# A change to a kernel

A Trainium2 kernel in raw Bass. Each change is traced through the code before it is run; then its result is given, and at the end why.

## The inputs

From the reference program:

~~~python
kernel_name = 'mk_cond_seq_d2_seqx_r8_66cf1c'
~~~

The reference program's inputs, by name, type and shape:

~~~text
x: float32 [32, 128, 128]
cond_256: float32 [32, 32]
fside_BxS_0: float32 [32, 128]
L0_cond_norm_w: float32 [128, 32]
L0_cond_up_w: float32 [1024, 128]
L0_cond_down_w: float32 [128, 512]
L1_cond_W_t1: float32 [128, 32]
L1_cond_b_t1: float32 [128]
L1_cond_W_t2: float32 [128, 128]
L1_cond_b_t2: float32 [128]
L1_cond_W_c: float32 [768, 128]
L1_cond_b_c: float32 [768]
L1_cond_W_qkv: float32 [384, 128]
L1_cond_b_qkv: float32 [384]
L1_cond_W_o: float32 [128, 128]
L1_cond_b_o: float32 [128]
L1_cond_W_f1: float32 [512, 128]
L1_cond_b_f1: float32 [512]
L1_cond_W_f2: float32 [128, 512]
L1_cond_b_f2: float32 [128]
~~~

## The kernel

This version passes the check below. Parts that the changes do not touch are left out, as marked.

~~~python
from contextlib import ExitStack
import numpy as np
import concourse.bass as bass
from concourse import mybir
F32 = mybir.dt.float32
BF16 = mybir.dt.bfloat16
ALU = mybir.AluOpType
ACT = mybir.ActivationFunctionType
X_AXIS = mybir.AxisListType.X
P = 128
B = 32
D = 128
C = 32
FF = 512
FC = FF // P
NH = 16
DH = D // NH
GRP = 4
GT = GRP * P
NG = B // GRP
# ... lines 21 to 30 left out
LATE = dict(cw=6 * D, b_c=6, wq=D, wk=D, wv=D, wo=D, f1=FF, f2=FF, b_q=1, b_k=1, b_v=1, b_o=1,
            b_f1=FC, b_f2=1)
def columns(widths):
    at, out = 0, {}
# ... lines 35 to 40 left out
class Count:
    def __init__(self, eng, i, width):
        self.eng, self.i, self.width, self.kept = eng, i, width, {}
        self.static = isinstance(i, int)
    def at(self, c, times=1, plus=0, now=False):
        by, add = self.width * times, c * times + plus
        if self.static:
            return by * self.i + add
        if (by, add) not in self.kept:
            self.kept[by, add] = self.eng.snap(self.i * by + add)
            if now:
                self.eng.to_reg(self.kept[by, add])
        return self.kept[by, add]
    def per(self, width):
        other = Count(self.eng, self.i, width)
        other.kept = self.kept
        return other
    def live(self, c, total):
        return not self.static or 0 <= self.width * self.i + c < total
def passes(eng, width, first, last, total, body):
    for i in range(first):
        body(Count(eng, i, width))
    with eng.Fori(first, last) as i:
        body(Count(eng, i, width))
    for i in range(last, total):
        body(Count(eng, i, width))
def build(nc, x, early, late, cond, out):
    x_d = x.rearrange("b t d -> t b d")
    out_d = out.rearrange("b t d -> t b d")
    with ExitStack() as ctx:
        def sb(name, shape, dt=F32):
            return ctx.enter_context(nc.sbuf_tensor(name, shape, dt))
        def sem(name):
            return ctx.enter_context(nc.semaphore(name))
        def sems(name, n):
            return [sem(f"{name}{k}") for k in range(n)]
        x_tok = sb("x_tok", [P, B * D])
# ... lines 78 to 83 left out
        def wl(name):
            a, b = LATE_AT[name]
            return w_late[:, a:b]
        eye = we("eye")
        eye_b = sb("eye_b", [P, P], BF16)
        ones = sb("ones", [P, P])
        scale0 = sb("scale0", [D, B])
# ... lines 91 to 93 left out
        mods = sb("mods", [D, 6, B])
# ... lines 95 to 103 left out
        half = sb("half", [P, B])
        rstd0 = sb("rstd0", [P, B])
        round_c, zero_c, eps_c = sb("round_c", [P, 1]), sb("zero_c", [P, 1]), sb("eps_c", [P, 1])
        xn0 = sb("xn0", [P, 2, D])
        h0T = sb("h0T", [D, 2, P])
        gate = sb("gate", [P, 2, FF])
        hid = sb("hid", [P, 2, FF])
        amax = sb("amax", [P, 4])
        qstep = sb("qstep", [P, 4])
        qscale = sb("qscale", [P, 4])
        ystep = sb("ystep", [P, 4])
        hrnd = sb("hrnd", [P, 2, FF])
        hint = sb("hint", [P, 2, FF], BF16)
        hintT = sb("hintT", [P, 2, FC, P], BF16)
        stats = sb("stats", [P, GRP, 6])
# ... lines 119 to 124 stand in the diff
        q_f = sb("q_f", [D, GT])
        k_f = sb("k_f", [D, GT])
        q_rest = sb("q_rest", [D, GT])
        k_rest = sb("k_rest", [D, GT])
        q_part = sb("q_part", [D, 3, GT], BF16)
        k_part = sb("k_part", [D, 3, GT], BF16)
        q_st = [sb(f"q_st{n}", [64, NH, GT], BF16) for n in range(2)]
        k_st = [sb(f"k_st{n}", [64, NH, GT], BF16) for n in range(2)]
# ... lines 133 to 141 left out
        oT = sb("oT", [D, B * P])
        projT = sb("projT", [D, GRP, P])
        g_act = sb("g_act", [P, FC, GT])
        yT = sb("yT", [D, GRP, P])
        out_t = sb("out_t", [P, GRP, D])
        psum = ctx.enter_context(nc.psum_tensor("psum", [P, 8, 512], F32))
        def bank(n):
            return psum[:, n, :]
        x_loaded, early_loaded, late_loaded, cond_loaded = sem("x_loaded"), sem("early_loaded"), sem("late_loaded"), sem("cond_loaded")
        const_set, half_set, eye_b_set, kv_const_set = sem("const_set"), sem("half_set"), sem("eye_b_set"), sem("kv_const_set")
        scale0_mm, scale0_set, t1_mm, t1_set, t2_mm, t2_set, c_set, mods_mm, mods_set = (
            sem(n) for n in ("scale0_mm", "scale0_set", "t1_mm", "t1_set", "t2_mm", "t2_set", "c_set", "mods_mm", "mods_set"))
# ... lines 154 to 163 stand in the diff
            sem("b_" + n) for n in ("m1", "mrest", "m2", "m", "mT_mm", "mT", "m_stacked", "oraw", "o4", "oinv", "otok", "oT_mm", "oT"))
        c_proj_mm, c_proj, c_res_mm, c_x2, c_stats, c_mv, c_var, c_rstd, c_xc, c_xn, c_xT, c_h2T, c_f2_mm, c_yT, c_y_mm, c_out, stored = (
            sem("c_" + n) for n in ("proj_mm", "proj", "res_mm", "x2", "stats", "mv", "var", "rstd", "xc", "xn", "xT", "h2T", "f2_mm", "yT", "y_mm", "out", "stored"))
        c_f1_mm, c_gelu = sems("c_f1_mm", FC), sems("c_gelu", FC)
        block = ctx.enter_context(nc.Block())
        def mm(o, w, m, start=True, stop=True):
            return nc.tensor.matmul(o, w, m, start=start, stop=stop)
        def tile_cols(t, off, n=1):
            return t[:, off:off + n * D] if isinstance(off, int) else t[:, bass.ds(off, n * D)]
        def col(t, c):
            return t[:, c:c + 1] if isinstance(c, int) else t[:, bass.ds(c, 1)]
        @block.sync
        def _(sp):
            sp.dma_start(w_cond[:, :], cond).then_inc(cond_loaded, 16)
            for g in range(0, NG, 2):
                sp.dma_start(x_tok[:, g * GT:(g + 2) * GT], x_d[:, g * GRP:(g + 2) * GRP, :]).then_inc(x_loaded, 16)
            sp.dma_start(w_late[:, :], late).then_inc(late_loaded, 16)
            def stack_q(g, rows):
                for r in rows:
                    sp.dma_start(q_st[g % 2][DH * r:DH * r + DH, :, :], q_part[:, Q_PART[r], :]).then_inc(q_stacked, 16)
            def stack_k(g, rows):
                for r in rows:
                    sp.dma_start(k_st[g % 2][DH * r:DH * r + DH, :, :], k_part[:, K_PART[r], :]).then_inc(k_stacked, 16)
            def attention(t):
                two = t.per(2)
                for j in range(8):
# ... lines 190 to 199 left out
                    if j % 4 == 3:
                        send_max()
                        if stacks:
                            ready, exps_done = two.at(g + 1, now=True), t.at(b + 1, now=True)
                            sp.wait_ge(g_q0, ready)
# ... lines 205 to 207 left out
                    elif j % 4 == 0:
                        if stacks:
                            ready = two.at(g + 1, now=True)
                            sp.wait_ge(g_q_split, ready)
                            stack_q(g, [3])
                        send_max()
                        if stacks:
                            stack_q(g, [4, 5])
                            sp.wait_ge(g_k0, ready)
                            stack_k(g, [0, 3, 5])
                    elif j % 4 == 1:
                        if stacks:
                            ready = two.at(g + 1, now=True)
                            sp.wait_ge(g_k_split, ready)
# ... lines 222 to 228 left out
            passes(sp, 8, 2, 4, 5, attention)
            def store(t):
                if t.live(-3, NG):
                    g = t.at(-3, GRP, now=True)
                    sp.wait_ge(c_out, t.at(-2))
                    dst = out_d[:, g:g + GRP, :] if t.static else out_d[:, bass.ds(g, GRP), :]
                    sp.dma_start(dst, out_t[:, :, :]).then_inc(stored, 16)
            passes(sp, 1, 4, 8, NG + 3, store)
            sp.wait_ge(stored, 16 * NG)
        @block.tensor
        def _(pe):
            pe.wait_ge(cond_loaded, 16)
            mm(bank(0)[:, 0:B], w_cond[:, B:B + D], w_cond[:, 0:B]).then_inc(scale0_mm, 1)
            mm(bank(1)[:, 0:B], w_cond[:, B + D:B + 2 * D], w_cond[:, 0:B]).then_inc(t1_mm, 1)
            pe.wait_ge(const_set, 1)
            pe.wait_ge(wabs_set, 1)
            mm(bank(2)[:, 0:1], ones[:, :], w_abs[:, :]).then_inc(wabs_mm, 1)
            pe.wait_ge(t1_set, 1)
            mm(bank(3)[:, 0:B], we("t2"), t1[:, :]).then_inc(t2_mm, 1)
# ... lines 248 to 253 left out
            pe.wait_ge(late_loaded, 16)
            for n in range(6):
                last = mm(bank(5)[:, n * B:(n + 1) * B], wl("cw")[:, n * D:(n + 1) * D], c_act[:, :])
            last.then_inc(mods_mm, 1)
            pe.wait_ge(mods_set, 6)
            pe.wait_ge(wternT_set, 1)
            pe.wait_ge(scale0_set, 1)
# ... lines 261 to 300 stand in the diff
                    qh, kh = qs[0:k_rows, q * HQ + h, t0:t0 + P], ks[0:k_rows, q * HQ + h, t0:t0 + P]
                    w, m = (qh, kh) if k_rows == K_MAX else (kh, qh)
                    last = mm(bank(base + q % 2)[:, h * P:(h + 1) * P], w, m)
                last.then_inc(sem_, 1)
            def attention(t):
                two = t.per(2)
                for j in range(8):
# ... lines 308 to 313 stand in the diff
                        if q == 0:
                            pe.wait_ge(m_stacked, t.at(b + 1, 16))
                        if q >= 2:
# ... lines 317 to 320 left out
                    def max_pass(q):
                        if not pre:
                            return
                        if q == 0 and j % 4 == 2:
                            pe.wait_ge(q_stacked, two.at(g, 16 * len(Q_PART)))
                            pe.wait_ge(k_stacked, two.at(g, 16 * len(K_PART)))
                        if q >= 2:
                            pe.wait_ge(b_max[q - 2], t.at(pb + 1))
                        elif t.live(pb - 1, B):
                            pe.wait_ge(b_max[q + 2], t.at(pb))
                        scores(pb % 8, q, b_s[q], K_MAX, 0)
                    def weigh(q):
# ... lines 333 to 335 left out
                        if q == 0 and j % 4 == 0:
                            pe.wait_ge(g_v, two.at(g - 1))
                        for r in range(HQ):
                            last = mm(bank(4)[VW * r:VW * (r + 1), q * P:(q + 1) * P],
                                      v_aug[:, g % 2, b % 4, q * HQ + r, :], probs[:, q, r, :])
                        last.then_inc(b_av[q], 1)
                    def to_tokens(c):
                        pe.wait_ge(b_oraw, t.at(c + 1))
                        for s in range(NQ):
                            last = nc.tensor.transpose(bank(5)[:, s * P:(s + 1) * P], o_raw[:, s, :], eye)
                        last.then_inc(b_o4, 1)
                    def to_features(c):
                        pe.wait_ge(b_otok, t.at(c + 1))
                        nc.tensor.transpose(bank(7)[:, 0:P], o_tok[:, :, :, :].rearrange("p a b c -> p (a b c)"), eye).then_inc(b_oT_mm, 1)
# ... lines 350 to 356 left out
                        pe.wait_ge(b_m, t.at(b + 2))
                    exp_pass(2)
                    if t.live(b + 1, B):
# ... lines 360 to 369 stand in the diff
                        pe.wait_ge(g_k, two.at(g))
                        for s in range(GRP):
# ... lines 372 to 384 stand in the diff
                    max_pass(3)
                    if t.live(b - 1, B):
                        if t.live(b + 1, B):
# ... lines 388 to 391 left out
                    if t.static and t.i == B // 8 and j == 7:
# ... lines 393 to 395 left out
            passes(pe, 8, 2, 4, 5, attention)
            pe.wait_ge(b_oT, B)
            def mlp(t):
                def up(f):
                    if t.live(-2, NG):
# ... lines 401 to 404 left out
                        elif t.live(-3, NG):
                            pe.wait_ge(c_gelu[f + 2], t.at(-2))
                        mm(bank(2 + f % 2), wl("f1")[:, f * P:(f + 1) * P], h2T).then_inc(c_f1_mm[f], 1)
                h2T = h1T[:, :, :]
                if t.live(0, NG):
                    if t.live(-1, NG):
                        pe.wait_ge(c_proj, t.at(0))
                    mm(bank(0), wl("wo"), tile_cols(oT, t.at(0, GT), GRP)).then_inc(c_proj_mm, 1)
                up(0)
                up(1)
                if t.live(0, NG):
# ... lines 416 to 418 left out
                    for s in range(GRP):
                        last = nc.tensor.transpose(bank(1)[:, s * P:(s + 1) * P], projT[:, s, :], eye)
# ... lines 421 to 423 left out
                if t.live(-1, NG):
                    pe.wait_ge(c_xn, t.at(0))
                    for s in range(GRP):
                        last = nc.tensor.transpose(bank(4)[:, s * P:(s + 1) * P], xn[:, s, :], eye)
                    last.then_inc(c_xT, 1)
                if t.live(-3, NG):
# ... lines 430 to 432 left out
                    for s in range(GRP):
                        last = nc.tensor.transpose(bank(6)[:, s * P:(s + 1) * P], yT[:, s, :], eye)
                    last.then_inc(c_y_mm, 1)
                if t.live(-2, NG):
                    if t.live(-3, NG):
                        pe.wait_ge(c_yT, t.at(-2))
                    for f in range(FC):
                        pe.wait_ge(c_gelu[f], t.at(-1))
                        last = mm(bank(5), wl("f2")[:, f * D:(f + 1) * D], g_act[:, f, :], f == 0, f == FC - 1)
                    last.then_inc(c_f2_mm, 1)
            passes(pe, 1, 4, 8, NG + 3, mlp)
        @block.scalar
        def _(act):
# ... lines 446 to 448 left out
            nc.scalar.activation(t1[:, :], bank(1)[:, 0:B], ACT.Silu, bias=we("b_t1")).then_inc(t1_set, 1)
            act.wait_ge(t2_set, 1)
            nc.scalar.activation(c_act[:, :], t2[:, :], ACT.Silu).then_inc(c_set, 1)
            act.wait_ge(x_loaded, 16 * (NG // 2))
            with act.Fori(0, B // 2) as i:
                nc.scalar.activation(tile_cols(oT, i * D), tile_cols(x_tok, i * D), ACT.Square,
# ... lines 455 to 482 stand in the diff
                    b = j - 8
                    on = t.live(b, B)
                    g = j // 4
# ... lines 486 to 488 left out
                    def save_features(c):
                        act.wait_ge(b_oT_mm, t.at(c + 1))
                        nc.scalar.activation(tile_cols(oT, t.at(c, P)), bank(7)[:, 0:P], ACT.Identity,
                                             bias=wl("b_v")).then_inc(b_oT, 1)
                    def exps(q):
                        act.wait_ge(b_s2[q], t.at(b + 1))
                        nc.scalar.activation(probs[:, q, :, :].rearrange("p a b -> p (a b)"), bank(2 + q % 2), ACT.Exp,
                                             scale=DH ** -0.5).then_inc(b_exp[q], 1)
# ... lines 497 to 500 left out
                    if t.live(b + 1, B):
                        act.wait_ge(b_mT_mm, t.at(b + 2))
                        nc.scalar.copy(m_T[:, (b + 1) % 2, :], bank(7).bitcast(BF16)[0:3 * NH, 0:P]).then_inc(b_mT, 1)
# ... lines 504 to 510 stand in the diff
                        nc.scalar.activation(k_f[:, :], bank(6), ACT.Identity, bias=wl("b_k")).then_inc(g_k, 1)
                    if j % 4 == 0 and two.live(g - 1, NG):
                        act.wait_ge(g_v_mm, two.at(g))
                        if t.static and t.i == 0:
                            act.wait_ge(kv_const_set, 4)
                        nc.scalar.copy(v_aug[:, (g - 1) % 2, :, :, 0:DH].rearrange("p s h d -> p (s h) d"),
                                       bank(6).rearrange("p (sh d) -> p sh d", d=DH)).then_inc(g_v, 1)
                    if on:
# ... lines 519 to 533 stand in the diff
                        nc.scalar.activation(q_f[:, :], bank(6), ACT.Identity, bias=wl("b_q")).then_inc(g_q, 1)
                    if t.static and t.i == B // 8 and j == 7:
                        save_raw(b)
                        save_features(b)
            passes(act, 8, 2, 4, 5, attention)
            def mlp(t):
                if t.live(-2, NG):
                    for f in range(FC):
# ... lines 542 to 544 left out
                        nc.scalar.activation(g_act[:, f, :], bank(2 + f % 2), ACT.Gelu_apprx_tanh,
                                             bias=wl("b_f1")[:, f:f + 1]).then_inc(c_gelu[f], 1)
            passes(act, 1, 4, 8, NG + 3, mlp)
        @block.vector
        def _(dve):
            v = nc.vector
            v.memset(ones[:, :], 1.0).then_inc(const_set, 1)
            v.memset(half[:, :], -0.5).then_inc(half_set, 1)
            v.memset(round_c[:, :], ROUND).then_inc(half_set, 1)
            v.memset(zero_c[:, :], 0.0).then_inc(half_set, 1)
            v.memset(eps_c[:, :], 1e-5).then_inc(half_set, 1)
            dve.wait_ge(early_loaded, 16)
            v.tensor_copy(eye_b[:, :], eye).then_inc(eye_b_set, 1)
            v.tensor_reduce(w_abs[:, :], we("down"), X_AXIS, ALU.add, apply_absolute_value=True).then_inc(wabs_set, 1)
            dve.wait_ge(scale0_mm, 1)
            v.tensor_scalar(scale0[:, :], bank(0)[:, 0:B], 1.0, None, ALU.add).then_inc(scale0_set, 1)
            dve.wait_ge(wabs_mm, 1)
            v.tensor_scalar(w_step[:, :], bank(2)[:, 0:1], 1.0 / (D * FF), 1e-5, ALU.mult, ALU.max).then_inc(wstep_set, 1)
# ... lines 563 to 565 left out
            v.tensor_scalar(w_rnd[:, :], we("down"), w_inv[:, :], ROUND, ALU.mult, ALU.add).then_inc(wrnd_set, 1)
            dve.wait_ge(wrnd_set, 1)
            v.tensor_scalar(w_int[:, :], w_rnd[:, :], -ROUND, 1.0, ALU.add, ALU.min).then_inc(wint_set, 1)
# ... lines 569 to 571 left out
            v.scalar_tensor_tensor(t2[:, :], bank(3)[:, 0:B], we("b_t2"), we("scale_fside"), ALU.add, ALU.add).then_inc(t2_set, 1)
# ... lines 573 to 575 left out
            for b in range(B // 2, B):
                v.tensor_tensor_reduce(tile_cols(oT, b * D), tile_cols(x_tok, b * D), tile_cols(x_tok, b * D), 1.0, 0.0,
                                       ALU.mult, ALU.add, col(ssq, b)).then_inc(ssq_dve, 1)
            dve.wait_ge(ssq_dve, B // 2)
            dve.wait_ge(ssq_act, B // 2)
            v.tensor_scalar(ms[:, :], ssq[:, :], 1.0 / D, 1e-6, ALU.mult, ALU.add).then_inc(ms_set, 1)
            dve.wait_ge(mods_mm, 1)
# ... lines 583 to 620 stand in the diff
                    b, pb = j - 8, j - 6
                    on, pre = t.live(b, B), t.live(pb, B)
                    g = j // 4
# ... lines 624 to 628 left out
                    def normalize(c):
                        heads = bank(5).rearrange("p (q r c) -> p q r c", q=NQ, c=VW)
                        dve.wait_ge(b_o4, t.at(c + 1))
                        v.reciprocal(o_inv[:, :, :], heads[:, :, :, DH]).then_inc(b_oinv, 1)
                        dve.wait_ge(b_oinv, t.at(c + 1))
                        v.tensor_tensor(o_tok[:, :, :, :].rearrange("p q r c -> p (q r) c"),
                                        bank(5).rearrange("p (h c) -> p h c", c=VW)[:, :, 0:DH],
                                        o_inv[:, :, :].rearrange("p q r -> p (q r)").unsqueeze(2).to_broadcast([P, NH, DH]),
                                        ALU.mult).then_inc(b_otok, 1)
                    maxima(0)
# ... lines 639 to 653 stand in the diff
                        m, parts = mx[:, pb % 2, :], m_part[:, pb % 2, :, :]
                        dve.wait_ge(b_max[3], t.at(pb + 1))
                        v.tensor_scalar(parts[:, 0, :], m, -1.0, None, ALU.mult).then_inc(b_m1, 1)
                        dve.wait_ge(b_m1, t.at(pb + 1))
                        v.scalar_tensor_tensor(m_rest[:, :], m, -1.0, parts[:, 0, :], ALU.mult, ALU.subtract).then_inc(b_mrest, 1)
                        dve.wait_ge(b_mrest, t.at(pb + 1))
# ... lines 660 to 673 stand in the diff
            def mlp(t):
                bo, bf2 = wl("b_o"), wl("b_f2")
                if t.live(0, NG):
                    dve.wait_ge(c_proj_mm, t.at(1))
                    for s in range(GRP):
                        last = v.tensor_scalar(projT[:, s, :], bank(0)[:, s * P:(s + 1) * P], bo,
                                               col(mods[:, 4, :], t.at(0, GRP, s)), ALU.add, ALU.mult)
                    last.then_inc(c_proj, 1)
                    xs = tile_cols(x_tok, t.at(0, GT), GRP)
# ... lines 683 to 685 left out
                    v.tensor_tensor(xs, bank(1), xs, ALU.add).then_inc(c_x2, 1)
                    v.drain()
                    for s in range(GRP):
                        v.bn_stats(stats[:, s, :], tile_cols(x_tok, t.at(0, GT, s * D)))
                    v.drain()
                    for s in range(GRP):
                        last = v.bn_aggr(mv[:, s, :], stats[:, s, :])
                    last.then_inc(c_mv, 1)
                if t.live(-1, NG):
                    dve.wait_ge(c_xT, t.at(0))
                    for s in range(GRP):
                        last = v.tensor_scalar(h1T[:, s, :], bank(4)[:, s * P:(s + 1) * P],
                                               col(mods[:, 2, :], t.at(-1, GRP, s)), col(mods[:, 3, :], t.at(-1, GRP, s)),
                                               ALU.mult, ALU.add)
                    last.then_inc(c_h2T, 1)
                if t.live(-3, NG):
# ... lines 702 to 704 left out
                    v.tensor_tensor(out_t[:, :, :].rearrange("p a b -> p (a b)"), bank(6),
                                    tile_cols(x_tok, t.at(-3, GT), GRP), ALU.add).then_inc(c_out, 1)
                if t.live(-2, NG):
                    dve.wait_ge(c_f2_mm, t.at(-1))
                    for s in range(GRP):
                        last = v.tensor_scalar(yT[:, s, :], bank(5)[:, s * P:(s + 1) * P], bf2,
                                               col(mods[:, 5, :], t.at(-2, GRP, s)), ALU.add, ALU.mult)
                    last.then_inc(c_yT, 1)
            passes(dve, 1, 4, 8, NG + 3, mlp)
        @block.gpsimd
        def _(pool):
# ... lines 716 to 720 left out
            pool.wait_ge(kv_const_set, 3)
            p.memset(v_aug[:, :, :, :, DH:DH + 1].rearrange("p n s h c -> p (n s h) c"), 1.0).then_inc(kv_const_set, 1)
            pool.wait_ge(half_set, 4)
# ... lines 724 to 743 stand in the diff
                                mv[:, :, 0].unsqueeze(2).to_broadcast([P, GRP, D]), ALU.subtract).then_inc(xc_set, 1)
                pool.wait_ge(var_set, n)
                p.tensor_tensor(rstd[:, :], var_e[:, :], half[:, 0:GRP], ALU.pow).then_inc(rstd_set, 1)
                pool.wait_ge(rstd_set, n)
                pool.wait_ge(xc_set, n)
                p.tensor_tensor(xn[:, :, :], xc[:, :, :], rstd[:, :].unsqueeze(2).to_broadcast([P, GRP, D]), ALU.mult).then_inc(xn_set, 1)
            def attention(t):
# ... lines 751 to 770 stand in the diff
                    pool.wait_ge(c_mv, t.at(1))
                    if t.live(-1, NG):
                        pool.wait_ge(c_xT, t.at(0))
                    normalize(t, t.at(0, GT), c_mv, c_var, c_rstd, c_xc, c_xn, t.at(1))
            passes(pool, 1, 4, 8, NG + 3, mlp)
def kernel(**inputs):
# ... lines 777 to 779 left out
    W = lambda n: a["L1_cond_" + n]
    by_dim = lambda m: m.reshape(NH, DH, -1).transpose(1, 0, 2).reshape(D, -1)
    cols = lambda v, n=1: v.reshape(n, P).T
    wq, wk, wv = W("W_qkv").reshape(3, D, D)
    bq, bk, bv = W("b_qkv").reshape(3, D)
    f2 = W("W_f2").T.reshape(FC, P, D).transpose(1, 0, 2).reshape(P, FF)
    early = np.concatenate([a["L0_cond_up_w"].T, a["L0_cond_down_w"], np.eye(P, dtype=np.float32), a["fside_BxS_0"].T,
                            cols(W("b_t1")), cols(W("b_t2")), W("W_t2").T], axis=1)
    late = np.concatenate([W("W_c").T, cols(W("b_c"), 6), by_dim(wq).T, by_dim(wk).T, wv.T, W("W_o").T, W("W_f1").T, f2,
# ... lines 789 to 798 left out
~~~

## The check

Each version is built for the chip and then run in the instruction-level simulator with its race detector on. The run must end, and the outputs must be finite and agree with the reference within bounds. A version can fail by a data race, a semaphore race, a deadlock, NaN or inf, wrong values, a read of memory that it has not written, or a refusal by the build. The simulator fills memory that was never written with NaN and refuses most reads of bytes that still belong to an earlier tile. The race detector takes semaphore waits and drains, with what follows from them, as order. Queue order serves between TensorE's matmuls and transposes, except in the row-tile case below; on another engine it does not order a compute instruction's write after an earlier compute instruction's read, whatever the distance. It also counts as data races, when nothing orders them, two engines on one PSUM bank and 32-partition quadrant, reads included; two matmuls from different row tiles of one tiling mode into one bank and quadrant; and two Pool instructions in which different Q7 cores both read or both write the same 16 partitions, the cores being counted from each operand's start partition. A wait on an engine's compute instruction covers its earlier compute instructions. Most reads of SBUF or PSUM bytes last written under another tensor's name are refused, padding included.

## Change 1, to the kernel above

~~~diff
--- before.py
+++ after.py
@@ -119,6 +119,9 @@
         mv = sb("mv", [P, GRP, 2])
         var_e = sb("var_e", [P, GRP])
         rstd = sb("rstd", [P, GRP])
+        neg_mean = sb("neg_mean", [P, GRP])
+        shift = sb("shift", [P, GRP])
+        xn_tile = sb("xn_tile", [P, 2, D])
         xc = sb("xc", [P, GRP, D])
         xn = sb("xn", [P, GRP, D])
         h1T = sb("h1T", [D, GRP, P])
@@ -154,10 +157,10 @@
         wabs_set, wabs_mm, wstep_set, winv_set, wrnd_set, wint_set, wtern_set, wternT_mm, wternT_set = (
             sem(n) for n in ("wabs_set", "wabs_mm", "wstep_set", "winv_set", "wrnd_set", "wint_set", "wtern_set", "wternT_mm", "wternT_set"))
         ssq_act, ssq_dve, ms_set, rstd0_set = sem("ssq_act"), sem("ssq_dve"), sem("ms_set"), sem("rstd0_set")
-        a_xn, a_xT, a_h0T, a_gate_mm, a_val_mm, a_gate, a_hid, a_amax, a_qstep, a_qscale, a_ystep, a_hrnd, a_hint, a_hintT_mm, a_hintT, a_y_mm, a_x1 = (
-            sem("a_" + n) for n in ("xn", "xT", "h0T", "gate_mm", "val_mm", "gate", "hid", "amax", "qstep", "qscale", "ystep", "hrnd", "hint", "hintT_mm", "hintT", "y_mm", "x1"))
-        g_stats, g_mv, g_var, g_rstd, g_xc, g_xn, g_xT, g_h1T, g_q_mm, g_k_mm, g_v_mm, g_q, g_k, g_q0, g_k0, g_v, g_split = (
-            sem("g_" + n) for n in ("stats", "mv", "var", "rstd", "xc", "xn", "xT", "h1T", "q_mm", "k_mm", "v_mm", "q", "k", "q0", "k0", "v", "split"))
+        a_xn, a_xT, a_h0T, a_gate_mm, a_val_mm, a_gate, a_hid, a_amax, a_qstep, a_qscale, a_ystep, a_hrnd, a_hint, a_hintT_mm, a_hintT, a_y_mm, a_x1, a_stats, a_mv, a_ln, a_lnT, a_h1T = (
+            sem("a_" + n) for n in ("xn", "xT", "h0T", "gate_mm", "val_mm", "gate", "hid", "amax", "qstep", "qscale", "ystep", "hrnd", "hint", "hintT_mm", "hintT", "y_mm", "x1", "stats", "mv", "ln", "lnT", "h1T"))
+        g_var, g_mean, g_rstd, g_shift, g_h1T, g_q_mm, g_k_mm, g_v_mm, g_q, g_k, g_q0, g_k0, g_v, g_split = (
+            sem("g_" + n) for n in ("var", "mean", "rstd", "shift", "h1T", "q_mm", "k_mm", "v_mm", "q", "k", "q0", "k0", "v", "split"))
         g_q_split, g_k_split, q_stacked, k_stacked = sem("g_q_split"), sem("g_k_split"), sem("q_stacked"), sem("k_stacked")
         b_s, b_max, b_s2, b_exp, b_av = (sems("b_" + n, NQ) for n in ("s", "max", "s2", "exp", "av"))
         b_m1, b_mrest, b_m2, b_m, b_mT_mm, b_mT, m_stacked, b_oraw, b_o4, b_oinv, b_otok, b_oT_mm, b_oT = (
@@ -261,40 +264,51 @@
             def gated_mlp(t):
                 for j in range(4):
                     if t.live(j - 1, B):
-                        n = (j - 1) % 2
-                        pe.wait_ge(a_h0T, t.at(j))
-                        if t.live(j - 3, B):
-                            pe.wait_ge(a_gate, t.at(j - 2))
+                        pe.wait_ge(a_xn, t.at(j))
+                        if t.live(j - 2, B):
+                            pe.wait_ge(a_h0T, t.at(j - 1))
+                        nc.tensor.transpose(bank(0)[:, 0:P], xn0[:, (j - 1) % 2, :], eye).then_inc(a_xT, 1)
+                    if t.live(j - 2, B):
+                        n = j % 2
+                        pe.wait_ge(a_h0T, t.at(j - 1))
+                        if t.live(j - 4, B):
+                            pe.wait_ge(a_gate, t.at(j - 3))
                         mm(bank(1 + n), h0T[:, n, :], we("up")[:, FF:2 * FF]).then_inc(a_gate_mm, 1)
-                    if t.live(j, B):
-                        pe.wait_ge(a_xn, t.at(j + 1))
-                        if t.live(j - 1, B):
-                            pe.wait_ge(a_h0T, t.at(j))
-                        nc.tensor.transpose(bank(0)[:, 0:P], xn0[:, j % 2, :], eye).then_inc(a_xT, 1)
-                    if t.live(j - 3, B):
-                        n = (j - 3) % 2
-                        pe.wait_ge(a_hint, t.at(j - 2))
-                        if t.live(j - 4, B):
-                            pe.wait_ge(a_hintT, t.at(j - 3))
+                    if t.live(j - 12, B):
+                        pe.wait_ge(a_ln, t.at(j - 11))
+                        if t.live(j - 13, B):
+                            pe.wait_ge(a_h1T, t.at(j - 12))
+                        nc.tensor.transpose(bank(7)[:, 0:P], xn_tile[:, j % 2, :], eye).then_inc(a_lnT, 1)
+                    if t.live(j - 4, B):
+                        n = j % 2
+                        pe.wait_ge(a_hint, t.at(j - 3))
+                        if t.live(j - 5, B):
+                            pe.wait_ge(a_hintT, t.at(j - 4))
                         for f in range(FC):
                             last = nc.tensor.transpose(bank(5).bitcast(BF16)[:, f * P:(f + 1) * P],
                                                        hint[:, n, f * P:(f + 1) * P], eye_b[:, :])
                         last.then_inc(a_hintT_mm, 1)
-                    if t.live(j - 1, B):
-                        n = (j - 1) % 2
-                        if t.live(j - 3, B):
-                            pe.wait_ge(a_hid, t.at(j - 2))
+                    if t.live(j - 2, B):
+                        n = j % 2
+                        if t.live(j - 4, B):
+                            pe.wait_ge(a_hid, t.at(j - 3))
                         mm(bank(3 + n), h0T[:, n, :], we("up")[:, 0:FF]).then_inc(a_val_mm, 1)
-                    if t.live(j - 4, B):
-                        n = (j - 4) % 2
-                        pe.wait_ge(a_hintT, t.at(j - 3))
-                        if t.live(j - 5, B):
-                            pe.wait_ge(a_x1, t.at(j - 4))
+                    if t.live(j - 5, B):
+                        n = (j - 5) % 2
+                        pe.wait_ge(a_hintT, t.at(j - 4))
+                        if t.live(j - 6, B):
+                            pe.wait_ge(a_x1, t.at(j - 5))
                         for f in range(FC):
                             last = mm(bank(6)[:, 0:D], hintT[:, n, f, :], w_ternT[:, f, :], f == 0, f == FC - 1)
                         last.then_inc(a_y_mm, 1)
-            passes(pe, 4, 2, 8, 9, gated_mlp)
-            pe.wait_ge(a_x1, B)
+                    if t.static and t.i == 9 and j == 0:
+                        pe.wait_ge(g_h1T, 1)
+                        pe.wait_ge(a_gate, B)
+                        mm(bank(1), wl("wq"), h1T[:, :, :]).then_inc(g_q_mm, 1)
+                        mm(bank(2), wl("wk"), h1T[:, :, :]).then_inc(g_k_mm, 1)
+            passes(pe, 4, 3, 8, 11, gated_mlp)
+            pe.wait_ge(a_h1T, B)
+            pe.wait_ge(g_k, 1)
             def scores(c, q, sem_, k_rows, base):
                 qs, ks, t0 = q_st[c // 4], k_st[c // 4], (c % 4) * P
                 for h in range(HQ):
@@ -308,6 +322,7 @@
                     b, pb = j - 8, j - 6
                     on, pre = t.live(b, B), t.live(pb, B)
                     g = j // 4
+                    first_group = t.static and t.i == 0 and g == 0
                     def exp_pass(q):
                         if not on:
                             return
@@ -360,10 +375,10 @@
                         nc.tensor.transpose(bank(7).bitcast(BF16)[0:3 * NH, 0:P],
                                             m_part[:, (b + 1) % 2, :, :].rearrange("p a h -> p (a h)"),
                                             eye_b[:, :]).then_inc(b_mT_mm, 1)
-                    if j % 4 == 2 and two.live(g, NG):
+                    if j % 4 == 2 and two.live(g, NG) and not first_group:
                         pe.wait_ge(g_h1T, two.at(g + 1))
                         mm(bank(6), wl("wq"), h1T[:, :, :]).then_inc(g_q_mm, 1)
-                    if j % 4 == 3 and two.live(g, NG):
+                    if j % 4 == 3 and two.live(g, NG) and not first_group:
                         pe.wait_ge(g_q, two.at(g + 1))
                         mm(bank(6), wl("wk"), h1T[:, :, :]).then_inc(g_k_mm, 1)
                     if j % 4 == 0 and two.live(g - 1, NG):
@@ -372,13 +387,6 @@
                             last = mm(bank(6)[:, s * D:(s + 1) * D], h1T[:, s, :], wl("wv"))
                         last.then_inc(g_v_mm, 1)
                     weigh(0)
-                    if j % 4 == 1 and two.live(g, NG):
-                        pe.wait_ge(g_xn, two.at(g + 1))
-                        if two.live(g - 1, NG):
-                            pe.wait_ge(g_v, two.at(g))
-                        for s in range(GRP):
-                            last = nc.tensor.transpose(bank(6)[:, s * P:(s + 1) * P], xn[:, s, :], eye)
-                        last.then_inc(g_xT, 1)
                     max_pass(2)
                     exp_pass(3)
                     weigh(1)
@@ -455,28 +463,46 @@
                                      accum_out=col(ssq, i)).then_inc(ssq_act, 1)
             def gated_mlp(t):
                 for j in range(4):
+                    if t.live(j - 2, B):
+                        n = j % 2
+                        act.wait_ge(a_gate_mm, t.at(j - 1))
+                        if t.live(j - 4, B):
+                            act.wait_ge(a_hid, t.at(j - 3))
+                        nc.scalar.activation(gate[:, n, :], bank(1 + n), ACT.Gelu).then_inc(a_gate, 1)
                     if t.live(j - 1, B):
-                        n = (j - 1) % 2
-                        act.wait_ge(a_gate_mm, t.at(j))
+                        act.wait_ge(a_xT, t.at(j))
                         if t.live(j - 3, B):
-                            act.wait_ge(a_hid, t.at(j - 2))
-                        nc.scalar.activation(gate[:, n, :], bank(1 + n), ACT.Gelu).then_inc(a_gate, 1)
-                    if t.live(j, B):
-                        act.wait_ge(a_xT, t.at(j + 1))
-                        if t.live(j - 2, B):
-                            act.wait_ge(a_val_mm, t.at(j - 1))
-                        nc.scalar.activation(h0T[:, j % 2, :], bank(0)[:, 0:P], ACT.Copy,
-                                             scale=col(scale0, t.at(j))).then_inc(a_h0T, 1)
-                    if t.live(j - 2, B):
-                        n = (j - 2) % 2
-                        act.wait_ge(a_qscale, t.at(j - 1))
-                        if t.live(j - 4, B):
-                            act.wait_ge(a_hint, t.at(j - 3))
+                            act.wait_ge(a_val_mm, t.at(j - 2))
+                        nc.scalar.activation(h0T[:, (j - 1) % 2, :], bank(0)[:, 0:P], ACT.Copy,
+                                             scale=col(scale0, t.at(j - 1))).then_inc(a_h0T, 1)
+                    if t.live(j - 11, B):
+                        m = (j - 11) % 4
+                        if m == 0:
+                            act.wait_ge(g_shift, t.per(1).at(-1))
+                        if t.live(j - 13, B):
+                            act.wait_ge(a_lnT, t.at(j - 12))
+                        nc.scalar.activation(xn_tile[:, (j - 11) % 2, :], tile_cols(x_tok, t.at(j - 11, D)), ACT.Identity,
+                                             scale=rstd[:, m:m + 1], bias=shift[:, m:m + 1]).then_inc(a_ln, 1)
+                    if t.live(j - 3, B):
+                        n, m = (j - 3) % 2, (j - 3) % 4
+                        act.wait_ge(a_qscale, t.at(j - 2))
+                        if t.live(j - 5, B):
+                            act.wait_ge(a_hint, t.at(j - 4))
                         nc.scalar.activation(hrnd[:, n, :], hid[:, n, :], ACT.Copy, bias=ROUND,
-                                             scale=qscale[:, (j - 2) % 4:(j - 2) % 4 + 1]).then_inc(a_hrnd, 1)
+                                             scale=qscale[:, m:m + 1]).then_inc(a_hrnd, 1)
+                    if t.live(j - 12, B):
+                        act.wait_ge(a_lnT, t.at(j - 11))
+                        nc.scalar.activation(tile_cols(oT, t.at(j - 12, P)), bank(7)[:, 0:P], ACT.Identity,
+                                             bias=col(mods[:, 1, :], t.at(j - 12)), scale=col(mods[:, 0, :], t.at(j - 12))).then_inc(a_h1T, 1)
+                    if t.static and t.i == 9 and j == 0:
+                        act.wait_ge(late_loaded, 16)
+                        act.wait_ge(g_q_mm, 1)
+                        nc.scalar.activation(q_f[:, :], bank(1), ACT.Identity, bias=wl("b_q")).then_inc(g_q, 1)
+                        act.wait_ge(g_k_mm, 1)
+                        nc.scalar.activation(k_f[:, :], bank(2), ACT.Identity, bias=wl("b_k")).then_inc(g_k, 1)
+            act.wait_ge(mods_set, 6)
             act.wait_ge(scale0_set, 1)
-            passes(act, 4, 2, 8, 9, gated_mlp)
-            act.wait_ge(late_loaded, 16)
+            passes(act, 4, 3, 8, 11, gated_mlp)
             def attention(t):
                 two = t.per(2)
                 for j in range(8):
@@ -504,7 +530,8 @@
                     if on:
                         exps(1)
                         exps(2)
-                    if j % 4 == 3 and two.live(g, NG):
+                    first_group = t.static and t.i == 0 and g == 0
+                    if j % 4 == 3 and two.live(g, NG) and not first_group:
                         act.wait_ge(g_k_mm, two.at(g + 1))
                         if two.live(g - 1, NG):
                             act.wait_ge(g_k_split, two.at(g))
@@ -519,15 +546,7 @@
                         exps(3)
                     if t.live(b - 1, B):
                         save_features(b - 1)
-                    if j % 4 == 1 and two.live(g, NG):
-                        act.wait_ge(g_xT, two.at(g + 1))
-                        if t.static and t.i == 0 and j == 1:
-                            act.wait_ge(mods_set, 6)
-                        for s in range(GRP):
-                            last = nc.scalar.activation(h1T[:, s, :], bank(6)[:, s * P:(s + 1) * P], ACT.Identity,
-                                                        bias=col(mods[:, 1, :], t.at(4 * g + s)), scale=col(mods[:, 0, :], t.at(4 * g + s)))
-                        last.then_inc(g_h1T, 1)
-                    if j % 4 == 2 and two.live(g, NG):
+                    if j % 4 == 2 and two.live(g, NG) and not first_group:
                         act.wait_ge(g_q_mm, two.at(g + 1))
                         if two.live(g - 1, NG):
                             act.wait_ge(g_q_split, two.at(g))
@@ -583,38 +602,62 @@
             dve.wait_ge(late_loaded, 16)
             for n in range(6):
                 v.tensor_scalar(mods[:, n, :], bank(5)[:, n * B:(n + 1) * B], wl("b_c")[:, n:n + 1], None, ALU.add).then_inc(mods_set, 1)
+            def first_part(ready, full, part, split, stacked, done, t, g):
+                dve.wait_ge(ready, t.at(g + 1))
+                if t.live(g - 1, NG):
+                    dve.wait_ge(split, t.at(g))
+                    dve.wait_ge(stacked, t.at(g, 16 * 6))
+                v.tensor_copy(part[:, 0, :], full[:, :]).then_inc(done, 1)
             def gated_mlp(t):
                 for j in range(4):
-                    if t.live(j - 3, B):
-                        n = (j - 3) % 2
-                        dve.wait_ge(a_hintT_mm, t.at(j - 2))
-                        if t.live(j - 5, B):
-                            dve.wait_ge(a_y_mm, t.at(j - 4))
+                    if t.live(j - 4, B):
+                        n = j % 2
+                        dve.wait_ge(a_hintT_mm, t.at(j - 3))
+                        if t.live(j - 6, B):
+                            dve.wait_ge(a_y_mm, t.at(j - 5))
+                            dve.wait_ge(a_x1, t.at(j - 5))
                         v.tensor_copy(hintT[:, n, :, :].rearrange("p a b -> p (a b)"), bank(5).bitcast(BF16)[:, 0:FF]).then_inc(a_hintT, 1)
-                    if t.live(j - 1, B):
-                        n, m = (j - 1) % 2, (j - 1) % 4
-                        dve.wait_ge(a_gate, t.at(j))
-                        dve.wait_ge(a_val_mm, t.at(j))
-                        if t.live(j - 3, B):
-                            dve.wait_ge(a_hrnd, t.at(j - 2))
+                    elif t.live(j - 6, B):
+                        dve.wait_ge(a_x1, t.at(j - 5))
+                    if t.live(j - 6, B):
+                        v.bn_stats(stats[:, j % 2, :], tile_cols(x_tok, t.at(j - 6, D))).then_inc(a_stats, 1)
+                    if t.live(j - 2, B):
+                        n, m = j % 2, (j - 2) % 4
+                        dve.wait_ge(a_gate, t.at(j - 1))
+                        dve.wait_ge(a_val_mm, t.at(j - 1))
+                        if t.live(j - 4, B):
+                            dve.wait_ge(a_hrnd, t.at(j - 3))
                         v.tensor_tensor(hid[:, n, :], bank(3 + n), gate[:, n, :], ALU.mult).then_inc(a_hid, 1)
-                        dve.wait_ge(a_hid, t.at(j))
+                        dve.wait_ge(a_hid, t.at(j - 1))
                         v.tensor_reduce(amax[:, m:m + 1], hid[:, n, :], X_AXIS, ALU.max, apply_absolute_value=True).then_inc(a_amax, 1)
-                    if t.live(j - 4, B):
-                        m = (j - 4) % 4
-                        xs = tile_cols(x_tok, t.at(j - 4, D))
-                        dve.wait_ge(a_y_mm, t.at(j - 3))
-                        dve.wait_ge(a_ystep, t.at(j - 3))
+                    if t.live(j - 5, B):
+                        m = (j - 5) % 4
+                        xs = tile_cols(x_tok, t.at(j - 5, D))
+                        dve.wait_ge(a_y_mm, t.at(j - 4))
+                        dve.wait_ge(a_ystep, t.at(j - 4))
                         v.scalar_tensor_tensor(xs, bank(6)[:, 0:D], ystep[:, m:m + 1], xs, ALU.mult, ALU.add).then_inc(a_x1, 1)
-                    if t.live(j - 1, B):
-                        m = (j - 1) % 4
-                        dve.wait_ge(a_amax, t.at(j))
+                    if t.live(j - 2, B):
+                        m = (j - 2) % 4
+                        dve.wait_ge(a_amax, t.at(j - 1))
                         v.tensor_scalar(qstep[:, m:m + 1], amax[:, m:m + 1], 1e-5, 1.0 / 127.0, ALU.max, ALU.mult).then_inc(a_qstep, 1)
-                        dve.wait_ge(a_qstep, t.at(j))
+                        if t.live(j - 6, B):
+                            dve.wait_ge(a_stats, t.at(j - 5))
+                            if j == 2 and t.live(j - 7, B):
+                                dve.wait_ge(g_mean, t.per(1).at(-1))
+                        dve.wait_ge(a_qstep, t.at(j - 1))
                         v.reciprocal(qscale[:, m:m + 1], qstep[:, m:m + 1]).then_inc(a_qscale, 1)
                         v.tensor_scalar(ystep[:, m:m + 1], qstep[:, m:m + 1], w_step[:, :], None, ALU.mult).then_inc(a_ystep, 1)
-            passes(dve, 4, 2, 8, 9, gated_mlp)
-            dve.wait_ge(a_x1, B)
+                    elif t.live(j - 6, B):
+                        dve.wait_ge(a_stats, t.at(j - 5))
+                        if j == 2:
+                            dve.wait_ge(g_mean, t.per(1).at(-1))
+                    if t.live(j - 6, B):
+                        m = (j - 6) % 4
+                        v.bn_aggr(mv[:, m, :], stats[:, j % 2, :]).then_inc(a_mv, 1)
+                    if t.static and t.i == 9 and j == 0:
+                        first_part(g_q, q_f, q_part, None, None, g_q0, t.per(1), -9)
+                        first_part(g_k, k_f, k_part, None, None, g_k0, t.per(1), -9)
+            passes(dve, 4, 3, 8, 11, gated_mlp)
             def attention(t):
                 two = t.per(2)
                 for j in range(8):
@@ -639,15 +682,6 @@
                     maxima(1)
                     if t.live(b - 1, B):
                         normalize(b - 1)
-                    if j % 4 == 0 and two.live(g, NG):
-                        if two.live(g - 1, NG):
-                            dve.wait_ge(g_xn, two.at(g))
-                        for s in range(GRP):
-                            v.bn_stats(stats[:, s, :], tile_cols(x_tok, t.at(j + s, D)))
-                        v.drain()
-                        for s in range(GRP):
-                            last = v.bn_aggr(mv[:, s, :], stats[:, s, :])
-                        last.then_inc(g_mv, 1)
                     maxima(2)
                     maxima(3)
                     if pre:
@@ -660,14 +694,11 @@
                         v.tensor_copy(parts[:, 1, :], m_rest[:, :]).then_inc(b_m2, 1)
                         dve.wait_ge(b_m2, t.at(pb + 1))
                         v.tensor_tensor(parts[:, 2, :], m_rest[:, :], parts[:, 1, :], ALU.subtract).then_inc(b_m, 1)
-                    for step, ready, full, part, split, stacked, done in (
-                            (2, g_q, q_f, q_part, g_q_split, q_stacked, g_q0), (3, g_k, k_f, k_part, g_k_split, k_stacked, g_k0)):
-                        if j % 4 == step and two.live(g, NG):
-                            dve.wait_ge(ready, two.at(g + 1))
-                            if two.live(g - 1, NG):
-                                dve.wait_ge(split, two.at(g))
-                                dve.wait_ge(stacked, two.at(g, 16 * 6))
-                            v.tensor_copy(part[:, 0, :], full[:, :]).then_inc(done, 1)
+                    if two.live(g, NG) and not (t.static and t.i == 0 and g == 0):
+                        if j % 4 == 2:
+                            first_part(g_q, q_f, q_part, g_q_split, q_stacked, g_q0, two, g)
+                        if j % 4 == 3:
+                            first_part(g_k, k_f, k_part, g_k_split, k_stacked, g_k0, two, g)
                     if t.static and t.i == B // 8 and j == 7:
                         normalize(b)
             passes(dve, 8, 2, 4, 5, attention)
@@ -724,20 +755,52 @@
             pool.wait_ge(ms_set, 1)
             p.tensor_tensor(rstd0[:, :], ms[:, :], half[:, :], ALU.pow).then_inc(rstd0_set, 1)
             pool.wait_ge(rstd0_set, 1)
+            def other_parts(t, g):
+                for full, part, rest, ready, done in ((q_f, q_part, q_rest, g_q0, g_q_split), (k_f, k_part, k_rest, g_k0, g_k_split)):
+                    pool.wait_ge(ready, t.at(g + 1))
+                    p.tensor_tensor(rest[:, :], full[:, :], part[:, 0, :], ALU.subtract).then_inc(g_split, 1)
+                    k = 4 if full is k_f else 2
+                    pool.wait_ge(g_split, t.at(g, 4, k - 1))
+                    p.tensor_tensor(part[:, 1, :], rest[:, :], zero_c[:, :].to_broadcast([P, GT]), ALU.add).then_inc(g_split, 1)
+                    pool.wait_ge(g_split, t.at(g, 4, k))
+                    p.tensor_tensor(part[:, 2, :], rest[:, :], part[:, 1, :], ALU.subtract).then_inc(done, 1)
+            def group_h1T(off):
+                p.tensor_tensor(h1T[:, :, :].rearrange("p s t -> p (s t)"), tile_cols(oT, off, GRP),
+                                zero_c[:, :].to_broadcast([P, GT]), ALU.add).then_inc(g_h1T, 1)
             def gated_mlp(t):
                 for j in range(4):
+                    ln, one = j == 2 and t.live(-8, B), t.per(1)
+                    if ln:
+                        if t.live(-12, B):
+                            pool.wait_ge(g_shift, one.at(-2))
+                        pool.wait_ge(a_mv, t.at(-4))
+                        p.tensor_tensor(var_e[:, :], mv[:, :, 1], eps_c[:, :].to_broadcast([P, GRP]), ALU.add).then_inc(g_var, 1)
+                        p.tensor_tensor(neg_mean[:, :], zero_c[:, :].to_broadcast([P, GRP]), mv[:, :, 0], ALU.subtract).then_inc(g_mean, 1)
                     if t.live(j, B):
                         if t.live(j - 2, B):
                             pool.wait_ge(a_xT, t.at(j - 1))
                         p.tensor_tensor(xn0[:, j % 2, :], tile_cols(x_tok, t.at(j, D)),
                                         col(rstd0, t.at(j)).to_broadcast([P, D]), ALU.mult).then_inc(a_xn, 1)
-                    if t.live(j - 2, B):
-                        n = (j - 2) % 2
-                        pool.wait_ge(a_hrnd, t.at(j - 1))
-                        if t.live(j - 4, B):
-                            pool.wait_ge(a_hintT_mm, t.at(j - 3))
+                    if t.live(j - 3, B):
+                        n = (j - 3) % 2
+                        pool.wait_ge(a_hrnd, t.at(j - 2))
+                        if t.live(j - 5, B):
+                            pool.wait_ge(a_hintT_mm, t.at(j - 4))
                         p.tensor_tensor(hint[:, n, :], hrnd[:, n, :], round_c[:, :].to_broadcast([P, FF]), ALU.subtract).then_inc(a_hint, 1)
-            passes(pool, 4, 2, 8, 9, gated_mlp)
+                    if ln:
+                        if t.live(-12, B):
+                            pool.wait_ge(a_ln, t.at(-8))
+                        pool.wait_ge(g_var, one.at(-1))
+                        p.tensor_tensor(rstd[:, :], var_e[:, :], half[:, 0:GRP], ALU.pow).then_inc(g_rstd, 1)
+                        pool.wait_ge(g_mean, one.at(-1))
+                        pool.wait_ge(g_rstd, one.at(-1))
+                        p.tensor_tensor(shift[:, :], neg_mean[:, :], rstd[:, :], ALU.mult).then_inc(g_shift, 1)
+                    if t.static and t.i == 8 and j == 3:
+                        pool.wait_ge(a_h1T, GRP)
+                        group_h1T(0)
+                    if t.static and t.i == 9 and j == 0:
+                        other_parts(one, -9)
+            passes(pool, 4, 3, 8, 11, gated_mlp)
             def normalize(t, off, mv_set, var_set, rstd_set, xc_set, xn_set, n):
                 p.tensor_tensor(var_e[:, :], mv[:, :, 1], eps_c[:, :].to_broadcast([P, GRP]), ALU.add).then_inc(var_set, 1)
                 p.tensor_tensor(xc[:, :, :], tile_cols(x_tok, off, GRP).rearrange("p (s d) -> p s d", s=GRP),
@@ -751,20 +814,13 @@
                 two = t.per(2)
                 for j in range(8):
                     g = j // 4
-                    if j % 4 == 0 and two.live(g, NG):
-                        pool.wait_ge(g_mv, two.at(g + 1))
-                        if two.live(g - 1, NG):
-                            pool.wait_ge(g_xT, two.at(g))
-                        normalize(t, two.at(g, GT), g_mv, g_var, g_rstd, g_xc, g_xn, two.at(g + 1))
-                    if j % 4 == 3 and two.live(g, NG):
-                        for full, part, rest, ready, done in ((q_f, q_part, q_rest, g_q0, g_q_split), (k_f, k_part, k_rest, g_k0, g_k_split)):
-                            pool.wait_ge(ready, two.at(g + 1))
-                            p.tensor_tensor(rest[:, :], full[:, :], part[:, 0, :], ALU.subtract).then_inc(g_split, 1)
-                            k = 4 if full is k_f else 2
-                            pool.wait_ge(g_split, two.at(g, 4, k - 1))
-                            p.tensor_tensor(part[:, 1, :], rest[:, :], zero_c[:, :].to_broadcast([P, GT]), ALU.add).then_inc(g_split, 1)
-                            pool.wait_ge(g_split, two.at(g, 4, k))
-                            p.tensor_tensor(part[:, 2, :], rest[:, :], part[:, 1, :], ALU.subtract).then_inc(done, 1)
+                    if two.live(g, NG) and not (t.static and t.i == 0 and g == 0):
+                        if j % 4 == 1:
+                            pool.wait_ge(g_v_mm, two.at(g))
+                            pool.wait_ge(a_h1T, two.at(g, 4, 4))
+                            group_h1T(two.at(g, GT))
+                        if j % 4 == 3:
+                            other_parts(two, g)
             passes(pool, 8, 2, 4, 5, attention)
             def mlp(t):
                 if t.live(0, NG):
~~~

### Trace

1. Hunks in order.
 - Buffers: adds `neg_mean`, `shift` [P,4] and `xn_tile` [P,2,D].
 - Semaphores: adds a_stats, a_mv, a_ln, a_lnT, a_h1T, g_mean, g_shift; drops g_stats, g_mv, g_xc, g_xn, g_xT.
 - PE gated_mlp: stages shifted by one, LN transpose into bank 7, first q/k matmuls in banks 1 and 2, passes (3, 8, 11).
 - PE attention: group 0 q/k skipped, xn transposes removed.
 - stages shifted by one, writes xn_tile, oT, q_f, k_f.
 - DVE: per-token bn_stats/bn_aggr, `first_part`.
 - Pool: var, mean, rstd, shift, `group_h1T`, `other_parts`.

2. Trip ranges. With width 4, `live(c, 32)` for a static i is 0 <= 4i+c < 32; inside Fori(3, 8) everything is live. At i=3 the deepest PE stage j-13 at j=0 gives -1, which is not a real token. What does the loop then do at j=0? `t.live(j - 12, B)` is token 0 at i=3, j=0: it waits a_ln >= 4*3-11 = 1, then a_h1T >= 4*3-12 = 0. A wait for 0 passes. The top trip i=7, j=3 gives j=3 → token 31, live. ACT at i=3: a_lnT >= j-12 = 0, harmless. DVE at i=3 is at most j-7, positive. Pool `t.live(-12)` at i=3: g_shift >= one.at(-2) = 1 and a_ln >= 4. The static rule would give 12-12=0, live as well. The range closes.

3. Last trips: PE token j-12 reaches 31 at 4i+j=43, i=10, j=3. Total 11 covers it.

4. LN chain for group m. bn_stats of token k at tick k+6, bn_aggr the same tick. Pool ln at j=2 of trip i with live(-8): group i-2, needs a_mv >= 4i-4. For i=2 that is 4, tokens 0 to 3, with token 3 at tick 9 (i=2, j=1). Pool sits at tick 10. ACT token k at tick k+11: token 0 at tick 11 waits g_shift >= i-1 = 1 at i=2, j=3. `m == 0` occurs at j=3, so one.at(-1) = i-1, right. PE transpose at k+12, ACT copy at k+12.

5. Does mv get overwritten before Pool reads it? Token 4 writes mv[:,0] at tick 10 (i=2, j=2) and live(j-7) holds (token 3 exists), so it waits g_mean >= one.at(-1) = 1. Var is issued before mean on Pool; a wait on an engine's compute instruction covers its earlier compute instructions. Token 0 sits at tick 6, i=1, j=2: live(j-7) = 4+2-7 = -1, not live. In the elif path (4i+j-2 >= 32, i >= 8, j=2: tick 34, token 28) it waits g_mean >= 7, group 6 done. Pool group 6's mean is issued at i=8, j=2. This closes.

6. Cycle check at tick 10. DVE waits g_mean, placed after a_qstep and before reciprocal. Pool's ln block at j=2 comes first: a_mv >= 4 was posted at DVE tick 9. But Pool first had to finish tick 9: hint of token 6, needing a_hrnd >= 7 (tick 9 ACT), needing a_qscale >= 7 from DVE token 6 at tick 8. Pool's own g_shift wait at i=3: >= 1, done. ACT tick 11 waits g_shift, which Pool issues at the end of tick 10 after hint of token 7, which needs hrnd 7 (ACT tick 10). ACT at tick 10 needs qscale of token 7 (DVE tick 9). No cycle. Pool `a_ln >= 4i-8` = 4 at i=3: tokens 0 to 3 at ACT ticks 11 to 14, and ACT tick 14's token 3 precedes hrnd in that tick. Pool is at tick 14 with hint token 11 needing a_hrnd >= 12 (ACT tick 14), after. ACT token 3 needs a_lnT >= 14-12 = 2 for xn_tile reuse (token 1, PE tick 13). Fine.

7. PE tick 14 ordering: transpose xn0 of token 13 waits a_xn >= 14 (Pool tick 13). Token 12's h0T follows. LN transpose of token 2 waits a_ln >= 3 (ACT tick 13, waiting a_gate_mm for token 11 and a_xT for token 12, all PE tick 13). a_h1T >= 2: token 1 at ACT tick 13, after hrnd. PE hint transpose of token 10 needs a_hint >= 11, Pool tick 13. All point backward or to the same tick upstream. DVE tick 14: hintT token 10 from PE tick 14; hid token 12 needs gate token 12 (ACT tick 14, gate_mm PE tick 14) and val_mm after it. ACT tick 14 h0T of token 13 needs a_val_mm >= 12 (token 11, PE tick 13). No cycle.

8. Buffer slots. h0T slot of token k is k%2: PE token j-2 uses j%2, ACT writes (j-1)%2. Token 13 overwrites token 11, guarded by val_mm >= 12. gate slot overwrite waits a_hid >= j-3 (token j-4). hid slot: hrnd >= j-3. hrnd: a_hint >= j-4 (token j-5). hint: a_hintT_mm >= j-4, token j-5. hintT: a_y_mm >= j-5 (token j-6). xn0: slot j%2, a_xT >= j-1 (token j-2). qscale m: new token j-2 overwrites j-6, whose hrnd came long before: DVE waited hrnd >= j-3. ystep's reader on DVE is token j-6's scalar_tensor_tensor at tick j-1; a_x1 >= j-5 is waited in the first block (token j-6). qstep's read by ystep of token j-6: does a later wait cover it? Waiting a_ystep >= j-4 at tick j (token j-5) covers it. amax is rewritten after a_qstep waits.

9. stats slot j%2: token j-6 overwrites token j-8's, read by bn_aggr at tick j-2 on DVE. DVE's order does not protect a write after a read. What DVE or cross-engine wait covers that bn_aggr? After it, tick j-1 issues hintT, and a_hid of token j-3; `dve.wait_ge(a_hid, t.at(j - 1))` at tick j-1 waits an instruction issued after tick j-2's bn_aggr, covering it. In the tail, at ticks 34 to 37, hid is gone: tick 36's token 30 write follows tick 34's bn_aggr; tick 35 waits a_stats >= 30, and that bn_stats is after tick 34's bn_aggr. Covered.

10. x_tok: bn_stats waits a_x1 >= j-5, token j-6. When the hintT block is live but live(j-6) is not, nothing is needed. ACT reads x_tok token j-11 after g_shift, covering x1 transitively.

11. oT: ACT's copy overwrites oT columns that had been Square and tensor_tensor_reduce scratch. For columns 16 to 31 DVE wrote those; ordered through ssq_dve wait → ms_set → Pool rstd0 → a_xn → PE → ACT. ACT's own Square writes are likewise covered by DVE's ssq_act wait. In attention `save_features(c)` writes oT column c for token c while Pool's group_h1T reads group g's columns. Group g at j=4g+1 reads tokens 4g to 4g+3 of tick 8i+j, while save_features is for b-1, about 9 behind; Pool's read for group g long precedes via g_h1T → q_mm → stacks → scores. Closed by that chain.

12. PSUM banks: bank 7 was LN only in this phase; attention uses it for m_T. Bank 0 holds xT; banks 1,2 gate; 3,4 val; 5 hintT; 6 y. Bank 5 held mods, read by DVE; ACT waits mods_set and PE waits mods_set >= 6 too. Early q/k at i=9, j=0: bank 1 and 2 free by a_gate >= 32, with gate of token 31 at ACT tick 33 (i=8, j=1). Good. h1T: Pool at i=8, j=3 waits a_h1T >= 4. wq needs late_loaded, waited before mods.

13. Early q: ACT at tick 36 waits g_q_mm; PE there waits g_h1T >= 1 from Pool tick 35, which needs a_h1T 4 long done. DVE `first_part(..., t.per(1), -9)`: t.at(-8) = 1 at i=9; live(-10, NG): 9-10 = -1, not live, so the None operands are not waited. Pool `other_parts(one, -9)`: ready >= 1; g_split at(-9, 4, k-1) = by 4*9 -36 + k-1 = k-1. With width 1, times 4, add is c*4+plus = -36+1. Right. Pool ln on trip 9 at j=2 (group 7) comes after other_parts at j=0: Pool waits g_q0 and g_k0, from DVE tick 36 end. DVE tick 36 (token 30) needs no g_mean beyond j=2. ACT tick 36: token 25 with m=1, needing nothing of group 7; group 6's shift was Pool trip 8. Group 7 at ACT tick 39, Pool tick 38. No cycle. Pool's a_ln at trip 9: >= 28, from tick 38's ACT: 4*9-8 = 28, token 27 at ACT tick 38. Token 27 there needs a_lnT >= 26. Fine; ACT tick 38 does not await Pool's tick 38.

14. Bank reuse afterwards: PE ends with a_h1T >= B and g_k >= 1. Bank 6 DVE reads end with a_x1 32: PE's a_h1T 32 depends through ACT's g_shift, Pool, a_mv, a_x1. Bank 5 through a_hintT. Banks 3,4 read by a_hid, earlier on DVE.

15. Attention: group 1 on PE at i=0, j=6: g_h1T >= 2; Pool at g=1, j=5 waits g_v_mm >= two.at(1) = 1 and a_h1T >= 8. g_v_mm for group 0 comes on PE at j=4. The h1T overwrite needs q, k and v matmuls of group 0 finished: v_mm is last. For g=1 `g_q` wait of 2 etc. are unchanged. Bank 6 for q of group 1: previously transposes waited g_v >= g; with that removed, q_mm at j%4==2 must follow ACT's read of bank 6 for v at j%4==0. The removed block held `pe.wait_ge(g_v, two.at(g))`. What else orders it? `weigh(0)` at j%4==0 of pass b waits `g_v >= two.at(g - 1)`, with b=j-8: at j=4, two.at(0) = 0, an older group. Pool's h1T wait is g_v_mm, not g_v. So PE's q_mm for group 1 at tick 6 waits g_h1T 2 ← Pool ← g_v_mm 1, and nothing printed there about ACT's v_aug copy.

16. Does another edge cover it? ACT issues the v copy at tick 4, then at tick 5 and 6 m_T copies (`b_mT`) and exps. PE would need to wait, directly or through another engine, on tick 4's v copy or on an ACT instruction after it. ACT's m_T copy at tick j is for token b+1 = j-7, first at j=7. For group 1 (i=0), ticks 4 to 6 have no live `on`, so ACT posts nothing between v copy and group 1's q: exps need j>=8, features need b-1. PE at tick 5 and 6 has max_pass for pb=j-6, waiting b_max from DVE and q_stacked/k_stacked of group 0, which precede v. The `m_stacked` needs b>=0. DVE's `b_max` at tick 6 derives from PE scores alone. ACT→g_q at 2 follows q_mm itself. So the q matmul into bank 6 and ACT's read of bank 6 for v of group 0 are unordered.

17. Correction check: could a left-out PE line (317 to 320, 350 to 356) wait g_v? Those belong to exp_pass, token conversions and the calls before exp_pass(2); their printed neighbours concern m_stacked, b_otok and b_m. At tick 6 exp_pass returns with `if not on`. The Pool's kv_const path feeds ACT's v copy, not back. h1T on Pool at j=5 depends on g_v_mm and a_h1T only. The finding stands: PE writes bank 6 while ACT may still read it, on all four quadrants.

18. Forecast: step 16 is met at group 1's q matmul; the race detector counts it whatever the timing. No deadlock or illegal operand was found before it; [P,1] broadcasts on Pool stay in SBUF. A data race on bank 6 is the expected first failure.

Verdict before the run: it fails with a data race (chance of passing: 10 in 100).

### Result

The version failed with a data race.

~~~text
PsumBankConflict: PSUM bank conflict (core 0): PE WRITE(psum) and the earlier Activation READ(psum) both use PSUM bank 6, partitions 0-31, and nothing orders them: the earlier instruction is Activation instruction #182 and engine PE is only synchronized with Activation instructions through #181.
Prior Instruction I-3068 : ACT TensorCopy wait:S[kv_const_set]>=4 out=[dt.float32@v_aug_set:[[4096, 128], [32, 64], [1, 8]]] in=[dt.float32@psum_set+3072:[[4096, 128], [1, 512]]]  update:S[g_v]++1
Current Instruction I-709 :  PE Matmult wait:S[g_h1T]>=2 out=[dt.float32@psum_set+3072:[[4096, 128], [1, 512]]] in=[dt.float32@h1T_set:[[512, 128], [1, 512]], dt.float32@w_late_set+774:[[2319, 128], [1, 128]]] start_tensor_calc=True stop_tensor_calc=True tile_size=(128, 128) tile_position=(0, 0)  update:S[g_q_mm]++1
~~~

## Trying a fix

Steps 15 and 16 found this fault. Activation #182 is group 0's v copy, posting g_v; the PE Matmult waiting g_h1T>=2 is group 1's wq product into bank 6. PE is ordered only through #181, so the removed g_v wait must return before that product.

~~~diff
--- before.py
+++ after.py
@@ -378,4 +378,5 @@
                     if j % 4 == 2 and two.live(g, NG) and not first_group:
                         pe.wait_ge(g_h1T, two.at(g + 1))
+                        pe.wait_ge(g_v, two.at(g))
                         mm(bank(6), wl("wq"), h1T[:, :, :]).then_inc(g_q_mm, 1)
                     if j % 4 == 3 and two.live(g, NG) and not first_group:
~~~

For every group after the first, g_v at two.at(g) means that ACT has read the previous v out of bank 6. The k and v products already wait for g_q and g_k, so the bank's cycle closes. ACT issues the v copy two ticks before this wait and needs only earlier PE work, so no deadlock should arise. The count is already used on PE. A later fault in the loop or the last MLP could still be hidden. Chance of passing: 85 in 100.

The patched version passed the check.

The pass confirms that the wait closes the conflict; the patched version was not run on a chip. It cures the fault and gives up the unsafe overlap of the q product with the v copy. The cause's "must return before that product" is too strong: Pool waiting for `g_v` before `group_h1T` would order it too. The forecast's "needs only earlier PE work" is false: in trip 0 the copy also waits for Pool's `kv_const_set`.

## Why change 1 failed

The check treats two engines on one PSUM bank and quadrant as a race unless waits or drains, with what follows from them, order the two. Before the change, PE's transposes into bank 6 waited for `g_v`, and the wq matmul followed them. The Trainium skill's page "PSUM — Partial Sum Buffer" gives the chip's rule: a TensorE write overlapping a ScalarE read there raises `PSUM_COLLISION`, and the v values could be wrong.

The trace in hindsight. The forecast was right, by the real cause. Steps 15 and 16 decided it: the removed `g_v` wait, then the search for another ACT to PE edge at ticks 4 to 6.

Step 16 is false in "then at tick 5 and 6 m_T copies (`b_mT`) and exps": as the same step goes on to say, the first m_T copy is at j=7 and no exps run before j=8. Its max_pass at tick 5 is idle too, since pb is -1 there. The printed code does not show that the stacks "precede v", only that they do not wait for its copy. None of this changes the verdict.

The message bears out that those of the left-out lines named in step 17 that had run by then held no such wait. The patched version passing supports the closures of steps 4 to 14 for the simulator only.

To carry over. When a removed block was the first writer of a PSUM bank and quadrant after another engine's read, check that the next writer of that bank and quadrant is ordered after that read's completion, not merely after the matmul that produced the data.
